# A change to a kernel

A Trainium2 kernel in Tile. Each change is traced through the code before it is run; then its result is given, and at the end why.

## The inputs

From the reference program:

~~~python
kernel_name = 'mk_gnn_ffn_d2_gnn_r16_4c6610'
~~~

The reference program's inputs, by name, type and shape:

~~~text
x: float32 [3125, 256]
src: int32 [103125]
dst: int32 [103125]
L0_gnn_W1: float32 [256, 256]
L0_gnn_al1: float32 [256]
L0_gnn_ar1: float32 [256]
L0_gnn_b1: float32 [256]
L0_gnn_W2: float32 [256, 256]
L0_gnn_al2: float32 [256]
L0_gnn_ar2: float32 [256]
L0_gnn_b2: float32 [256]
L0_gnn_W3: float32 [256, 256]
L0_gnn_al3: float32 [256]
L0_gnn_ar3: float32 [256]
L0_gnn_b3: float32 [256]
L0_ffn_gate_w: float32 [256, 16]
L0_ffn_gate_b: float32 [16]
L0_ffn_w1: float32 [16, 256, 512]
L0_ffn_w2: float32 [16, 256, 512]
L0_ffn_w3: float32 [16, 512, 256]
L1_gnn_W: float32 [256, 256]
L1_gnn_M: float32 [256, 256]
L1_ffn_W1: float32 [256, 1024]
L1_ffn_b1: float32 [1024]
L1_ffn_Wg: float32 [1024, 8]
L1_ffn_bg: float32 [8]
L1_ffn_Wd: float32 [8, 1024, 256]
L1_ffn_bd: float32 [8, 256]
~~~

## The kernel

This version passes the check below. Parts that the changes do not touch are left out, as marked.

~~~python
from contextlib import ExitStack
import math
import concourse.bass as bass
import concourse.tile as tile
from concourse import mybir
from concourse.bass import ds
from concourse.masks import make_identity
from concourse._compat import with_exitstack
F32 = mybir.dt.float32
F16 = mybir.dt.float16
BF16 = mybir.dt.bfloat16
I32 = mybir.dt.int32
# ... lines 13 to 15 left out
OP = mybir.AluOpType
# ... lines 17 to 19 left out
P = 128
N = 3125
NT = 25
LAST = N - (NT - 1) * P
NP = NT * P
D = 256
KD = D // P
# ... lines 27 to 34 left out
NX0, HID0 = 16, 512
NX1, HID1 = 8, 1024
EPS = 1e-5
CHUNK = 512
# ... lines 39 to 41 left out
    return bass.AP(tensor=ap.tensor, offset=ap.offset, ap=[[0, P], [1, n]])
def build_adjacency(tc, src, dst, ident, ct, neg):
    nc = tc.nc
    with tc.tile_pool(name="edges", bufs=1) as ep, \
# ... lines 46 to 52 left out
        nc.gpsimd.iota(iota_s, pattern=[[1, P]], base=0, channel_multiplier=0,
                       allow_small_or_imprecise_dtypes=True)
        iota_k = ep.tile([P, NT * W], F16, name="iota_k")
        nc.gpsimd.iota(iota_k, pattern=[[1, NT * W]], base=1, channel_multiplier=0,
                       allow_small_or_imprecise_dtypes=True)
# ... lines 58 to 60 left out
        with tc.tile_pool(name="eps", bufs=2, space=PSUM) as pp:
# ... lines 62 to 119 left out
             tc.tile_pool(name="acc", bufs=1, space=PSUM) as ap_, \
# ... lines 121 to 129 left out
                    acc = ap_.tile([P, 4, 512], F32, name="acc")
# ... lines 131 to 178 left out
        mv = one.tile([P, NT, 2], F32, name="mv")
        for t in range(NT):
            st = wp.tile([P, 6], F32, name="st")
            nc.vector.bn_stats(st, x[:, t])
            nc.vector.bn_aggr(mv[:, t], st)
        rstd = one.tile([P, NT], F32, name="rstd")
# ... lines 185 to 194 left out
    ps = pp.tile([P, D], F32, name="ps_m")
# ... lines 196 to 199 left out
    for j, to in enumerate((el, er)):
# ... lines 201 to 206 left out
    at = wp.tile([P, n, e], F32, name="fm_at")
    nc.vector.tensor_tensor(at, p, m[:, :, None].to_broadcast([P, n, e]), op=OP.is_equal)
    places = iota[:, None, :].to_broadcast([P, n, e])
    nc.vector.tensor_tensor(at, at, places, op=OP.mult)
# ... lines 211 to 280 left out
                    acc = op_.tile([P, D + 1], F32, name="acc")
# ... lines 282 to 304 left out
                    yT = wp.tile([P, KD, P], F32, name="yT")
# ... lines 306 to 342 left out
                a = ep.tile([P, KD, HID0], F32, name="w1")
                nc.sync.dma_start(a, w1[e].rearrange("(k p) h -> p k h", p=P))
                b = ep.tile([P, KD, HID0], F32, name="w2")
                nc.scalar.dma_start(b, w2[e].rearrange("(k p) h -> p k h", p=P))
                o = ep.tile([P, nh, D], F32, name="w3")
                nc.sync.dma_start(o, w3[e].rearrange("(k p) f -> p k f", p=P))
                for c, n in CHUNKS:
                    hid = hp.tile([P, nh, CHUNK], F32, name="hid")
# ... lines 351 to 390 left out
    nh = HID1 // P
# ... lines 392 to 404 left out
    row = cp.tile([nh, P], F32, name="t_b1r")
# ... lines 406 to 408 left out
        ps = pp.tile([P, nh], F32, name="ps_b1")
# ... lines 410 to 414 left out
    a, b1, g, gb, d, db, ones = weights
    nh = HID1 // P
# ... lines 417 to 430 left out
            pz = pg.tile([P, CHUNK // P, NX1], F32, name="ps_z")
# ... lines 432 to 452 left out
CAP0 = 512
EACH = 3
# ... lines 455 to 460 left out
ROW0 = D + 2
# ... lines 462 to 466 left out
    before = cp.tile([P, P], BF16, name="before")
    nc.gpsimd.memset(before, 1.0)
    nc.gpsimd.affine_select(before, before, pattern=[[1, P]], compare_op=OP.is_gt, fill=0.0, base=0,
                            channel_multiplier=-1)
    every = cp.tile([P, P], BF16, name="every")
    nc.gpsimd.memset(every, 1.0)
    return before, every
def table(nc, pool, behind, func):
    one = pool.tile([P, 1], F32, name="table")
    nc.scalar.activation(one, behind[:, 0:1], func, scale=0.0, bias=1.0)
def keep_warm(nc, ps, held, rows, times):
    for _ in range(times):
        nc.tensor.matmul(ps, held, rows, start=True, stop=True)
def independent(tc, group, made):
    tc.declare_no_dep(made.ins, group=group, reason="rows of different tokens")
    tc.add_to_no_dep_group(group, made.ins)
class Router:
    def __init__(self, tc, cp, ident, eps, iota, count, rows, sums, gate_w, gate_b, table):
        nc = self.nc = tc.nc
        self.table = table
        self.tc, self.ident, self.eps, self.iota, self.rows, self.sums = tc, ident, eps, iota, rows, sums
        self.before, self.every = count
# ... lines 489 to 501 left out
        nc.vector.tensor_scalar(self.off, self.real, -float(NX0 * NP), float(NX0 * NP), op0=OP.mult, op1=OP.add)
        self.pre = cp.tile([P, NT + 1, NX0], BF16, name="pre0")
        nc.gpsimd.memset(self.pre[:, 0], 0.0)
# ... lines 505 to 514 stand in the diff
        rstd = wp.tile([P, 2, n], F32, name="g_rstd")
        own = []
# ... lines 517 to 534 stand in the diff
                for k in range(KD):
                    nc.tensor.transpose(ps[:, k], row[:, k * P:(k + 1) * P], self.ident)
                xT = wp.tile([P, KD, P], F32, name="g_xT")
                nc.scalar.copy(xT, ps)
# ... lines 539 to 552 stand in the diff
            nc.vector.tensor_tensor(wt[:, 1], m2, wt[:, 0], op=OP.mult)
            sel = wp.tile([P, n, NX0], BF16, name="g_sel")
# ... lines 555 to 565 stand in the diff
            for j, hot in enumerate((hot1, hot2)):
                nc.vector.tensor_tensor(hot, hot, place, op=OP.mult)
# ... lines 568 to 570 left out
            for i, t in enumerate(tiles):
                other = rp.tile([P, ROW0], F32, name="row2")
                nc.scalar.copy(other[:, :D], own[i][:, :D])
                for j, row in enumerate((own[i], other)):
                    nc.gpsimd.tensor_copy(row[:, D:D + 1], self.node[:, t:t + 1])
                    nc.gpsimd.tensor_copy(row[:, D + 1:], wt[:, j, i:i + 1])
# ... lines 577 to 589 stand in the diff
        own = cp.tile([1, NX0], F32, name="more_own")
        nc.vector.tensor_scalar(own, total, float(EACH * P + SHARE), None, op0=OP.is_gt)
        nc.vector.scalar_tensor_tensor(end[:, 0, NX0:], total, float(EACH * P), own, op0=OP.is_gt, op1=OP.add)
# ... lines 593 to 595 left out
        table = self.table
        nc.vector.tensor_scalar(table[:, 2, 0:1], end[:, 4, 2 * NX0 - 1:], float(2 * BETWEEN), None, op0=OP.is_gt)
        slot = cp.tile([1, SUBS], F32, name="more_slot")
        nc.gpsimd.iota(slot, pattern=[[1, SUBS]], base=0, channel_multiplier=0, allow_small_or_imprecise_dtypes=True)
        last = cp.tile([1, SUBS], F32, name="more_last")
        nc.gpsimd.iota(last, pattern=[[0, SUBS // 2], [SHARE, 2]], base=NX0 * NP, channel_multiplier=0,
                       allow_small_or_imprecise_dtypes=True)
# ... lines 603 to 605 left out
        expert = cp.tile([1, SUBS], F32, name="more_expert")
# ... lines 607 to 610 left out
        nc.vector.tensor_reduce(skip, done, AX.X, OP.add)
        nc.vector.tensor_tensor(slot, slot, skip, op=OP.subtract)
# ... lines 613 to 618 stand in the diff
    nq = EACH
    with tc.tile_pool(name="rw", bufs=3) as ep, tc.tile_pool(name="rx", bufs=2) as xp, \
         tc.tile_pool(name="rs", bufs=2) as sp, tc.tile_pool(name="ry", bufs=3) as yp, \
         tc.tile_pool(name="rm", bufs=1) as mp, tc.tile_pool(name="rw3", bufs=2) as op_, \
         tc.tile_pool(name="rpt", bufs=2, space=PSUM) as tp, \
         tc.tile_pool(name="rp1", bufs=2, space=PSUM) as pp, \
# ... lines 625 to 631 stand in the diff
            for k in range(KD):
                ps = tp.tile([P, EACH * P], F32, name="ps_x")
                for q in range(nq):
                    nc.tensor.transpose(ps[:, q * P:(q + 1) * P], xs[:, q, k * P:(k + 1) * P], ident)
                nc.scalar.copy(xsT[:, k], ps)
            return xs, xsT
        def fetch(e, behind):
# ... lines 639 to 648 stand in the diff
            return a, b, o
        def first(xsT, a, b):
            hid = xp.tile([P, nh, EACH * P], F32, name="hid")
            for j in range(nh):
                p1 = pp.tile([P, EACH * P], F32, name="ps_h1")
                p2 = pp.tile([P, EACH * P], F32, name="ps_h2")
                for ps, w in ((p1, a), (p2, b)):
                    for k in range(KD):
                        nc.tensor.matmul(ps, w[:, k, j * P:(j + 1) * P], xsT[:, k], start=(k == 0),
                                         stop=(k == KD - 1))
                s = sp.tile([P, EACH * P], F32, name="silu")
                nc.scalar.activation(s, p1, AF.Silu)
                nc.vector.tensor_tensor(hid[:, j], s, p2, op=OP.mult)
            return hid, s
        def second(e, xs, hid, o, between=None):
            who = xp.tile([P, nq], I32, name="who")
            nc.gpsimd.tensor_copy(who, xs[:, :, D])
            for q in range(nq):
                if q == nq - 1 and between:
                    between()
                ps = po.tile([P, D], F32, name="ps_o")
                for j in range(nh):
                    nc.tensor.matmul(ps, hid[:, j, q * P:(q + 1) * P], o[:, j], start=(j == 0),
                                     stop=(j == nh - 1))
                y = yp.tile([P, D], F32, name="y")
                nc.vector.tensor_scalar(y, ps, xs[:, q, D + 1:D + 2], None, op0=OP.mult)
                independent(tc, f"sums{e}", nc.gpsimd.indirect_dma_start(
                    out=sums[:, :], out_offset=bass.IndirectOffsetOnAxis(ap=who[:, q:q + 1], axis=0),
                    in_=y, in_offset=None, bounds_check=NP + CAP0 - 1, oob_is_err=True, compute_op=OP.add))
# ... lines 678 to 697 left out
            ps = tp.tile([P, KD, P], F32, name="ps_x")
# ... lines 699 to 712 left out
            ps = tp.tile([P, nh, P], F32, name="ps_x")
# ... lines 714 to 718 left out
        def second_more(slot, xs, hid, own):
# ... lines 720 to 723 left out
            for half, *_ in own:
                y = yp.tile([P, D], F32, name="y")
                nc.vector.tensor_scalar(y[:SHARE], ps[half], xs[half, D + 1:D + 2], None, op0=OP.mult)
                who = yp.tile([P, 1], I32, name="who1")
                nc.gpsimd.tensor_copy(who[:SHARE], xs[half, D:D + 1])
# ... lines 729 to 739 stand in the diff
            more = [first_more((e - 3) // 2)] if e % 2 and 0 <= e - 3 < 2 * BETWEEN else []
            if e + 1 < NX0:
                turned = turn(e + 1)
# ... lines 743 to 745 left out
        keep_warm(nc, po.tile([P, D], F32, name="ps_o"), ident, hid[:, nh - 1, :D], 16)
# ... lines 747 to 757 left out
def routed_top1(tc, x, xnT, ident, iota, count, weights, rows, out, over):
    nc = tc.nc
    before, every = count
    (a, b1, (g, fold), gb), (d, bd) = weights
    nh = HID1 // P
    with tc.tile_pool(name="u1", bufs=1) as cp:
        first = cp.tile([P, NX1], F32, name="first")
        nc.gpsimd.iota(first, pattern=[[NP, NX1]], base=0, channel_multiplier=0,
                       allow_small_or_imprecise_dtypes=True)
        node = cp.tile([P, NT], F32, name="node")
        nc.gpsimd.iota(node, pattern=[[P, NT]], base=0, channel_multiplier=1,
                       allow_small_or_imprecise_dtypes=True)
# ... lines 770 to 775 left out
        pre = cp.tile([P, NT + 1, NX1], BF16, name="pre")
        nc.vector.memset(pre[:, 0], 0.0)
        table = cp.tile([1, 2, SLOTS], I32, name="table")
        warm = cp.tile([P, P], F32, name="warm")
        nc.gpsimd.memset(warm, 0.0)
        rest = cp.tile([1, 1], I32, name="rest")
# ... lines 782 to 806 left out
                ps = pg.tile([P, CHUNK // P, NX1], F32, name="ps_z")
# ... lines 808 to 813 left out
                sel = wp.tile([P, nt, NX1], BF16, name="sel")
# ... lines 815 to 825 left out
                to = wp.tile([P, nt], I32, name="to")
# ... lines 827 to 833 left out
                    row = rp.tile([P, ROW1], F32, name="row")
# ... lines 835 to 886 left out
                who = sp.tile([P, 1], I32, name="who")
# ... lines 888 to 912 left out
        def pools(stack, bufs):
            return [stack.enter_context(tc.tile_pool(name=name, bufs=b, **kw)) for name, b, kw in (
# ... lines 915 to 918 left out
        more = nc.values_load(rest[0:1, 0:1], min_val=0, max_val=1, skip_runtime_bounds_check_because="0 or 1")
        with tc.If(more > 0), ExitStack() as stack:
            slots(range(USUAL, SLOTS), pools(stack, 2))
PAIR = 2 * P
GROUPS = [(c, min(PAIR, N - c)) for c in range(0, N, PAIR)]
LIMIT = 60.0
# ... lines 925 to 930 stand in the diff
SOME = 6
ROW = D + 2
APART = 2
FEW = 2 * APART
# ... lines 935 to 937 left out
BATCH_OF = 4
BATCHES_OF = [(t, k, min(BATCH_OF, n - k)) for t, n in SLOTS_OF for k in range(0, n, BATCH_OF)]
RING = 5
# ... lines 941 to 947 left out
def attention_weights(tc, cp, one, layers, i, behind=None):
    nc = tc.nc
    w, al, ar, b = layers[i]
    we = cp.tile([P, KD, D + 2], F32, name="we")
    at = cp.tile([P, 2, D], F32, name="wa")
    bt = cp.tile([P, D], F32, name="wb")
    if behind is not None:
        for to in (we[:, 0], at[:, 0], at[:, 1], bt):
# ... lines 956 to 959 left out
    def products(behind=None):
# ... lines 961 to 972 left out
def block(big, d=D):
    return big.tile([P, NT * ROW], F32, name="big")[:, :NT * d].rearrange("p (t d) -> p t d", d=d)
class Sources:
    def __init__(self, tc, big, small):
        self.nc = tc.nc
        self.h = block(big, ROW)
        self.rho = self.h[:, :, D + 1]
        self.lr = small.tile([P, 2, NT], F32, name="lr")
        for to in (self.h[:, NT - 1], self.lr[:, :, NT - 1]):
            self.nc.gpsimd.memset(to, 0.0)
    def put(self, pp, t, r, xTs, w, at=()):
        self.keep(t, r, self.multiply(pp, r, xTs, w, at))
    def multiply(self, pp, r, xTs, w, at=()):
        nc, pss = self.nc, []
        for i, xT in enumerate(xTs):
            ps = at[i] if i < len(at) else pp.tile([P, D + 2], F32, name="ps_m")
# ... lines 989 to 992 left out
    def keep(self, t, r, pss):
        nc, n = self.nc, len(pss)
        for i, ps in enumerate(pss):
            nc.vector.tensor_scalar(self.lr[:r, :, t + i], ps[:r, D:], -HELD, HELD, op0=OP.max, op1=OP.min)
        nc.scalar.activation(self.h[:r, t:t + n, D], self.lr[:r, 0, t:t + n], AF.Exp, scale=0.2)
# ... lines 998 to 1004 stand in the diff
        top = cp.tile([P, 4], F32, name="top")
        x = block(big)
        with tc.tile_pool(name="dp", bufs=6) as pmp, tc.tile_pool(name="ds", bufs=2) as sp, \
             tc.tile_pool(name="dpa", bufs=2, space=PSUM) as ap_, \
             tc.tile_pool(name="dpm", bufs=2, space=PSUM) as pp:
            first = ExitStack()
# ... lines 1011 to 1013 left out
            we, bt, products = attention_weights(tc, wl, cp, layers, 0)
# ... lines 1015 to 1025 left out
            mv = small.tile([P, NT, 2], F32, name="mv")
            rstd = small.tile([P, 2, NT], F32, name="rstd")
            def statistics(t0, n):
                for t in range(t0, t0 + n):
                    st = sp.tile([P, 6], F32, name="st")
# ... lines 1031 to 1038 left out
            turned = ap_.tile([P, 2, CHUNK], F32, name="acc")
            made = ap_.tile([P, 2, CHUNK], F32, name="acc")
# ... lines 1041 to 1043 left out
            def turn(a):
                c, n = GROUPS[a]
                xTs = []
                for j, q in enumerate(range(0, n, P)):
                    t, r = (c + q) // P, min(P, n - q)
                    xn = sp.tile([P, D], F32, name=f"y{j}")
                    (nc.gpsimd if j else nc.vector).tensor_scalar(xn, x[:, t], mv[:, t, 0:1], rstd[:, 0, t:t + 1],
                                                                  op0=OP.subtract, op1=OP.mult)
                    to = turned[:, a % 2, j * D:(j + 1) * D]
                    for k in range(KD):
                        nc.tensor.transpose(to[:, k * P:(k + 1) * P], xn[:, k * P:(k + 1) * P], ident)
                    xT = sp.tile([P, KD, P], F32, name=f"yT{j}")
                    nc.scalar.copy(xT, to.rearrange("p (k r) -> p k r", k=KD))
                    xTs.append(xT[:, :, :r])
                return xTs
# ... lines 1059 to 1064 left out
            for a, (c, n) in enumerate(GROUPS):
# ... lines 1066 to 1070 left out
                if 2 * a == EARLY - 2:
                    spreads(EARLY, NT - EARLY)
                    locator.finish(0, pp, mv[:, NT - 1, 0:1])
                later = turn(a + 1) if a + 1 < len(GROUPS) else None
                now.put(pp, c // P, min(P, n), xTs, we, [made[:, a % 2, :D + 2]])
# ... lines 1076 to 1083 stand in the diff
                                        ident)
                tau = sp.tile([P, PAIR], F32, name="tau")
                nc.scalar.activation(tau[:, :n], ps[:, :n], AF.Exp, scale=-0.8)
                return tau
            def onward_steps(at, y, t, r, name, nxt, w, save):
                held = {}
                def turn():
                    ps = pp.tile([P, KD, P], F32, name="ps_m")
                    for k in range(KD):
                        nc.tensor.transpose(ps[:, k, :r], y()[:r, k * P:(k + 1) * P], ident[:r, :r])
                    yT = held["yT"] = sp.tile([P, KD, P], F32, name=name)
                    nc.scalar.activation(yT[:, :, :r], ps[:, :, :r], AF.Relu)
# ... lines 1096 to 1106 left out
            later = []
            tau_next = None
# ... lines 1109 to 1111 left out
            for i in range(3):
                last = i == 2
                bt_i = bt
                if last:
                    wp = third.enter_context(tc.tile_pool(name="ro", bufs=2))
# ... lines 1117 to 1124 stand in the diff
                    we_n, bt, products = attention_weights(tc, wl, cp, layers, i + 1, now.rho[:, NT - 1:])
                    products()
                apart_now, now_apart = i == 1, []
                if apart_now:
                    hold = ExitStack()
                    hp = hold.enter_context(tc.tile_pool(name="hp", bufs=1))
                    raws[0] = hp
                    hq = hold.enter_context(tc.tile_pool(name="hq", bufs=1, space=PSUM))
                    def finished(t, acc, b=bt_i, nxt=nxt, w=we_n):
# ... lines 1134 to 1137 left out
                        soon.extend(onward_steps(now_step[0] + 1, lambda: acc, t, P, "yT1", nxt, w, None))
                    now_apart += apart.events(finished)
# ... lines 1140 to 1153 stand in the diff
                        for q, t, r in tiles:
                            xi = sp.tile([P, D], F32, name=f"y{q // P}")
                            nc.sync.dma_start(xi[:r], x_in[t * P:t * P + r])
                            nc.gpsimd.tensor_tensor(xi[:r], xi[:r], bt_i[:r], op=OP.add)
                            rest.append(xi)
# ... lines 1159 to 1168 stand in the diff
                            locator.find(FIND.index((a, s)) + 1, kp, tau[:, 0:1])
                        later.sort(key=lambda e: e[0])
                        while later and later[0][0] <= s:
# ... lines 1172 to 1182 left out
                        else:
                            of = (s + FEW) % NT if last and a == 0 else s
                            pm = pmp.tile([P, PAIR], F32, name="pm")
                            nc.vector.scalar_tensor_tensor(pm[:, :n], tau[:, :n], now.rho[:, of:of + 1],
                                                           edges[:, of, :n], op0=OP.max, op1=OP.mult)
# ... lines 1188 to 1193 stand in the diff
                            prepare[a, s]()
                        if apart_now and (a, s) == (APART, BEGIN):
                            apart.begin(hp, hq, pp, now.lr)
# ... lines 1197 to 1203 left out
                        if s == 2 and fills:
                            for e in empties:
                                nc.gpsimd.tensor_scalar(e, tau[:, 0:1], 0.0, None, op0=OP.mult)
                        if s % 8 == 2 and fills:
                            fills.pop(0)()
# ... lines 1209 to 1215 stand in the diff
                        if r0 <= P // 2:
                            both = sp.tile([P, D], F32, name="y1")
                            nc.scalar.copy(both[:r0], acc[P // 2:P // 2 + r0, 0, :D])
                            nc.scalar.copy(col[:r0, 1:], acc[P // 2:P // 2 + r0, 0, D:D + 1])
                            nc.vector.tensor_tensor(both[:r0], acc[:r0, 0, :D], both[:r0], op=OP.add)
                            nc.vector.tensor_tensor(col[:r0, 1:], weight, col[:r0, 1:], op=OP.add)
                            weight, acc = col[:r0, 1:], both[:, None]
                        nc.vector.tensor_scalar(col[:r0, :nt], weight, 1e-30, None, op0=OP.max)
# ... lines 1224 to 1230 stand in the diff
                                to, add = y[:r], b[:r]
# ... lines 1232 to 1242 stand in the diff
                            for k in range(KD):
                                nc.tensor.transpose(ps[:, k, :r], rest[j][:r, k * P:(k + 1) * P], ident[:r, :r])
                            yT = sp.tile([P, KD, P], F32, name=f"yT{j}")
# ... lines 1246 to 1263 left out
                if apart_now:
                    hold.close()
                nc.vector.tensor_reduce(top[:, i:i + 1], now.lr, AX.XY, OP.max, apply_absolute_value=True)
# ... lines 1267 to 1272 stand in the diff
            most = cp.tile([4, 1], F32, name="most")
            nc.vector.tensor_reduce(most, ps, AX.X, OP.max)
            ps = pp.tile([1, 4], F32, name="ps_m")
# ... lines 1276 to 1282 stand in the diff
        st = wp.tile([P, 6], F32, name="n_st")
        nc.vector.bn_stats(st, x[:, t0 + i])
        nc.vector.bn_aggr(mv[:, i], st)
    rstd = wp.tile([P, n], F32, name="n_rstd")
# ... lines 1287 to 1291 left out
        ps = pp.tile([P, KD, P], F32, name="ps_n")
# ... lines 1293 to 1295 left out
def dense_sum(tc, x, xnT, counts, ws, wm, ident, eps, total):
    nc = tc.nc
    with tc.tile_pool(name="s1", bufs=1) as cp, tc.tile_pool(name="sb", bufs=4) as bp, \
         tc.tile_pool(name="sy", bufs=2) as yp, \
         tc.tile_pool(name="spm", bufs=2, space=PSUM) as mp, tc.tile_pool(name="spo", bufs=2, space=PSUM) as po, \
         tc.tile_pool(name="spt", bufs=2, space=PSUM) as tp:
        seen = cp.tile([P, NT * len(GROUPS)], F32, name="seen")
        msg = cp.tile([P, NT, 2, D], F32R, name="msg")
        for t0, n in PIECES:
            normalised(nc, yp, tp, x, t0, n, xnT, ident, eps)
            for t in range(t0, t0 + n):
                ps = mp.tile([P, D], F32, name="ps_m")
# ... lines 1308 to 1311 left out
        later = []
# ... lines 1313 to 1316 left out
            acc = po.tile([P, 2, 2, D], F32, name="acc")
# ... lines 1318 to 1338 left out
        row = cp.tile([P, 1], F32, name="seen_row")
# ... lines 1340 to 1342 left out
        ps = mp.tile([1, 1], F32, name="ps_m")
        nc.tensor.matmul(ps, row, ones, start=True, stop=True)
# ... lines 1345 to 1348 left out
def hidden_weights(nc, cp, w1, b1, wg, bg, behind):
    nh = HID1 // P
    a = cp.tile([P, KD, HID1], F32, name="t_w1")
    nc.gpsimd.tensor_copy(a[:, 0, 0:1], behind)
    nc.sync.dma_start(a, w1.rearrange("(k p) f -> p k f", p=P))
    g = cp.tile([P, nh, QUAD], F32, name="t_wg")
    nc.gpsimd.memset(g, 0.0)
    nc.gpsimd.tensor_copy(g[:, 0, 0:1], behind)
    nc.sync.dma_start(g[:, :, :NX1], wg.rearrange("(k p) e -> p k e", p=P))
    gb = cp.tile([P, NX1], F32, name="t_bg")
    nc.gpsimd.tensor_copy(gb[:, 0:1], behind)
    nc.sync.dma_start(gb, spread(bg, NX1))
    fold = cp.tile([P, NX1], F32, name="t_fold")
    nc.gpsimd.memset(fold, 0.0)
    for q in range(0, P, QUAD):
        nc.gpsimd.affine_select(fold, fold, pattern=[[-1, NX1]], compare_op=OP.not_equal, fill=1.0, base=-q,
                                channel_multiplier=1)
    col = cp.tile([P, nh], F32, name="t_b1")
    nc.gpsimd.tensor_copy(col[:, 0:1], behind)
    nc.sync.dma_start(col, b1.rearrange("(k p) -> p k", p=P))
    return a, col, (g, fold), gb
# ... lines 1370 to 1393 left out
        self.ident = ident
# ... lines 1395 to 1488 left out
    def __init__(self, tc, cp, op, at, counts):
        nc = self.nc = tc.nc
        self.low, self.low32, self.key, self.op, self.counts = at.low, at.low32, at.key, op, counts
        self.iota_s = cp.tile([P, P], F16, name="iota_s")
        nc.gpsimd.iota(self.iota_s, pattern=[[1, P]], base=0, channel_multiplier=0,
                       allow_small_or_imprecise_dtypes=True)
        self.iota_k = cp.tile([P, KP], F16, name="iota_k")
        nc.gpsimd.iota(self.iota_k, pattern=[[1, KP]], base=1, channel_multiplier=0,
                       allow_small_or_imprecise_dtypes=True)
        self.made = {}
        end = GROUPS[-1][1]
        nc.gpsimd.memset(counts_of(counts, len(GROUPS) - 1)[:, :, end:end + end % 2], 0.0)
# ... lines 1501 to 1553 left out
    def __init__(self, tc, cp, dram, locator, before, every, ident, top):
        nc = self.nc = tc.nc
        self.cp, self.dram, self.locator, self.ident, self.top = cp, dram, locator, ident, top
        self.before, self.every = before, every
        self.ends = cp.tile([P, FEW + 1, 2], F32, name="ends")
        self.key = cp.tile([P, FEW], F32, name="heavy_key")
        self.width = sum(n for _, n in SLOTS_OF)
        self.who = cp.tile([P, self.width], I32, name="apart_who")
        self.table = dram.tile([N, ROW], F32, name="apart_rows")
# ... lines 1563 to 1657 left out
    def fetch(self, b):
        nc = self.nc
        row = self.hp.tile([P, BATCH_OF, ROW], F32, name="apart_row", bufs=RING)
        q = sum(m for _, _, m in BATCHES_OF[:b])
        for j in range(BATCHES_OF[b][2]):
            nc.gpsimd.indirect_dma_start(
                out=row[:, j], out_offset=None, in_=self.table[:, :],
                in_offset=bass.IndirectOffsetOnAxis(ap=self.who[:, q + j:q + j + 1], axis=0))
        self.ring[b] = row
# ... lines 1667 to 1727 left out
def routed(ctx: ExitStack, tc: tile.TileContext, i: dict, out: bass.AP, over):
    nc = tc.nc
    const = ctx.enter_context(tc.tile_pool(name="const", bufs=1))
    dram = ctx.enter_context(tc.tile_pool(name="dram", bufs=1, space=DRAM))
    ident, eps, iota = constants(tc, const)
    count = counters(tc, const)
    rows0 = dram.tile([NX0 * NP + P, ROW0], F32, name="rows0")
    rows = dram.tile([NX1 * NP + P, ROW1], F32, name="rows1")
    sums = dram.tile([NP + CAP0, D], F32, name="sums0")
    layers = [[i[f"L0_gnn_{n}{j}"] for n in ("W", "al", "ar", "b")] for j in (1, 2, 3)]
    big = ctx.enter_context(tc.tile_pool(name="big", bufs=2))
    early = ctx.enter_context(tc.tile_pool(name="early", bufs=1))
# ... lines 1740 to 1754 stand in the diff
    weights = hidden, output_weights(nc, late, *(i["L1_ffn_" + n] for n in ("Wd", "bd")))
    routed_top1(tc, x, xnT, ident, iota[:, NX0 - NX1:], count, weights, rows, out, over[:, 1:2])
def load_nodes(nc, x, x_in, first=0, end=NT):
# ... lines 1758 to 1776 left out
def general(ctx: ExitStack, tc: tile.TileContext, i: dict, out: bass.AP):
    nc = tc.nc
    const = ctx.enter_context(tc.tile_pool(name="gen", bufs=1))
# ... lines 1780 to 1828 left out
~~~

## The check

Each version is built for the chip and then run in the instruction-level simulator with its race detector on. The run must end, and the outputs must be finite and agree with the reference within bounds. A version can fail by a data race, a semaphore race, a deadlock, NaN or inf, wrong values, a read of memory that it has not written, or a refusal by the build. The simulator fills memory that was never written with NaN and refuses most reads of bytes that still belong to an earlier tile. Tile gives a tile its slot at its first write; tiles of one tag take their slots in the order in which the code first writes them, while other ready work may be reordered; a deadlock over slots is found when the kernel is built.

## Change 1, to the kernel above

~~~diff
--- before.py
+++ after.py
@@ -505,10 +505,19 @@
         self.first = cp.tile([P, NX0], F32, name="first0")
         nc.gpsimd.iota(self.first, pattern=[[NP, NX0]], base=0, channel_multiplier=0,
                        allow_small_or_imprecise_dtypes=True)
+        self.sent = 0
+        self.bump = cp.tile([P, 1], F32, name="bump")
         self.node = cp.tile([P, NT], F32, name="node0")
         nc.gpsimd.iota(self.node, pattern=[[P, NT]], base=0, channel_multiplier=1,
                        allow_small_or_imprecise_dtypes=True)
-    def group(self, wp, rp, pp, x, t0, n):
+    def reserve(self, pp):
+        nc = self.nc
+        ps = pp.tile([P, 1], F32, name="ps_z")
+        nc.tensor.matmul(ps, self.every, self.pre[:, self.sent, 0:1], start=True, stop=True)
+        nc.vector.tensor_scalar(self.bump, ps, -1.0, float(EACH * P), op0=OP.mult, op1=OP.add)
+        nc.vector.tensor_scalar(self.bump, self.bump, 0.0, None, op0=OP.max)
+        nc.vector.tensor_tensor(self.first[:, 0:1], self.first[:, 0:1], self.bump, op=OP.add)
+    def group(self, wp, rp, pp, x, t0, n, apart=False, before_last=False):
         tc, nc = self.tc, self.nc
         tiles = range(t0, t0 + n)
         mv = wp.tile([P, n, 2], F32, name="g_mv")
@@ -517,18 +526,19 @@
         def norm():
             for i, t in enumerate(tiles):
                 st = wp.tile([P, 6], F32, name="g_st")
-                nc.vector.bn_stats(st, x[:, t])
+                nc.vector.bn_stats(st, x[:, i])
                 nc.vector.bn_aggr(mv[:, i], st)
             nc.scalar.activation(rstd[:, 1], mv[:, :, 1], AF.Sqrt, bias=self.eps)
-            table(nc, wp, rstd[:, 1], AF.Exp)
+            if not apart:
+                table(nc, wp, rstd[:, 1], AF.Exp)
             nc.vector.reciprocal(rstd[:, 0], rstd[:, 1])
-            nc.sync.dma_start(self.sums[t0 * P:(t0 + n) * P].rearrange("(t p) f -> p t f", p=P), x[:, t0:t0 + n])
+            nc.sync.dma_start(self.sums[t0 * P:(t0 + n) * P].rearrange("(t p) f -> p t f", p=P), x[:, :n])
         z = wp.tile([P, n, NX0], F32, name="g_z")
         def gate():
             pz = pp.tile([P, n, NX0], F32, name="ps_z")
             for i, t in enumerate(tiles):
                 row = rp.tile([P, ROW0], F32, name="row")
-                nc.vector.tensor_scalar(row[:, :D], x[:, t], mv[:, i, 0:1], rstd[:, 0, i:i + 1], op0=OP.subtract,
+                nc.vector.tensor_scalar(row[:, :D], x[:, i], mv[:, i, 0:1], rstd[:, 0, i:i + 1], op0=OP.subtract,
                                         op1=OP.mult)
                 own.append(row)
                 ps = pp.tile([P, KD, P], F32, name="ps_x")
@@ -539,14 +549,15 @@
                 for k in range(KD):
                     nc.tensor.matmul(pz[:, i], xT[:, k], self.gw[:, k], start=(k == 0), stop=(k == KD - 1))
             nc.vector.tensor_tensor(z, pz, self.gb[:, None, :].to_broadcast([P, n, NX0]), op=OP.add)
-        def send():
+        chosen = []
+        def choose():
             m1, hot1 = first_max(nc, wp, z, n, NX0, self.iota)
             nc.vector.scalar_tensor_tensor(z, hot1, -BIG, z, op0=OP.mult, op1=OP.add)
             m2, hot2 = first_max(nc, wp, z, n, NX0, self.iota)
             wt = wp.tile([P, 2, n], F32, name="g_wt")
             nc.vector.tensor_tensor(m2, m2, m1, op=OP.subtract)
             nc.scalar.activation(m2, m2, AF.Exp)
-            if t0 + n == NT - 1:
+            if before_last:
                 table(nc, wp, m2, AF.Sqrt)
             nc.vector.tensor_scalar(wt[:, 0], m2, 1.0, None, op0=OP.add)
             nc.vector.reciprocal(wt[:, 0], wt[:, 0])
@@ -555,11 +566,16 @@
             both = wp.tile([P, n, NX0], F32, name="g_both")
             nc.vector.tensor_tensor(both, hot1, hot2, op=OP.add)
             nc.vector.tensor_tensor(sel, both, self.real[:, t0:t0 + n, None].to_broadcast([P, n, NX0]), op=OP.mult)
-            for i, t in enumerate(tiles):
-                nc.vector.tensor_tensor(self.pre[:, t + 1], self.pre[:, t], sel[:, i], op=OP.add)
+            k = self.sent
+            self.sent += n
+            for i in range(n):
+                nc.vector.tensor_tensor(self.pre[:, k + i + 1], self.pre[:, k + i], sel[:, i], op=OP.add)
+            chosen.extend((hot1, hot2, wt, sel, k))
+        def send():
+            hot1, hot2, wt, sel, k = chosen
             rank = pp.tile([P, n, NX0], F32, name="ps_z")
             nc.tensor.matmul(rank, self.before, sel, start=True, stop=False)
-            nc.tensor.matmul(rank, self.every, self.pre[:, t0:t0 + n], start=False, stop=True)
+            nc.tensor.matmul(rank, self.every, self.pre[:, k:k + n], start=False, stop=True)
             place = wp.tile([P, n, NX0], F32, name="g_place")
             nc.vector.tensor_tensor(place, rank, self.first[:, None, :].to_broadcast([P, n, NX0]), op=OP.add)
             to = wp.tile([P, 2, n], I32, name="g_to")
@@ -577,13 +593,15 @@
                     independent(tc, "rows0", nc.gpsimd.indirect_dma_start(
                         out=self.rows[:, :], out_offset=bass.IndirectOffsetOnAxis(ap=to[:, j, i:i + 1], axis=0),
                         in_=row, in_offset=None, bounds_check=NX0 * NP - 1, oob_is_err=False))
-        return norm, gate, send
+        return norm, gate, choose, send
     def finish(self, cp, pp, over):
         nc = self.nc
         total = pp.tile([1, NX0], F32, name="ps_z")
         nc.tensor.matmul(total, self.every[:, 0:1], self.pre[:, NT], start=True, stop=True)
-        nc.scalar.copy(self.pre[0:1, 0], total)
-        keep_warm(nc, pp.tile([P, (NT + 1) * NX0], F32, name="ps_x"), self.every, self.pre.rearrange("p t e -> p (t e)"), 32)
+        places = cp.tile([1, NX0], F32, name="more_total")
+        nc.vector.tensor_copy(places, total)
+        nc.vector.tensor_tensor(places[:, 0:1], places[:, 0:1], self.bump[0:1], op=OP.add)
+        total = places
         nc.vector.tensor_reduce(over, total, AX.X, OP.max)
         end = cp.tile([1, 5, 2 * NX0], F32, name="more_end")
         nc.vector.memset(end, 0.0)
@@ -613,6 +631,52 @@
         nc.vector.tensor_scalar(slot, slot, float(SHARE), float(EACH * P), op0=OP.mult, op1=OP.add)
         nc.vector.scalar_tensor_tensor(slot, expert, float(NP), slot, op0=OP.mult, op1=OP.add)
         nc.vector.tensor_tensor(table[:, 1], slot, last, op=OP.min)
+class FirstExpert:
+    def __init__(self, tc, room, wp, ident, rows, sums, w1, w2, w3):
+        nc = self.nc = tc.nc
+        self.tc, self.wp, self.ident, self.rows, self.sums = tc, wp, ident, rows, sums
+        nh = HID0 // P
+        parts = [KD * HID0, KD * HID0, nh * D, EACH * ROW0, KD * EACH * P, nh * EACH * P, EACH]
+        at = [sum(parts[:k]) for k in range(len(parts) + 1)]
+        a, b, o, xs, xsT, hid, who = (room[:, at[k]:at[k + 1]] for k in range(len(parts)))
+        self.a, self.b = (to.rearrange("p (k h) -> p k h", k=KD) for to in (a, b))
+        self.o = o.rearrange("p (k f) -> p k f", k=nh)
+        self.xs = xs.rearrange("p (q f) -> p q f", q=EACH)
+        self.xsT = xsT.rearrange("p (k r) -> p k r", k=KD)
+        self.hid = hid.rearrange("p (j r) -> p j r", j=nh)
+        self.who = who.bitcast(I32)
+        for to, w in ((self.a, w1), (self.b, w2), (self.o, w3)):
+            nc.sync.dma_start(to, w[0].rearrange("(k p) h -> p k h", p=P))
+    def load(self):
+        self.nc.sync.dma_start(self.xs, self.rows[:EACH * P].rearrange("(q p) f -> p q f", p=P))
+    def turn(self, pp):
+        nc = self.nc
+        for q in range(EACH):
+            ps = pp.tile([P, KD, P], F32, name="ps_m")
+            for k in range(KD):
+                nc.tensor.transpose(ps[:, k], self.xs[:, q, k * P:(k + 1) * P], self.ident)
+            nc.scalar.copy(self.xsT[:, :, q * P:(q + 1) * P], ps)
+        nc.gpsimd.tensor_copy(self.who, self.xs[:, :, D])
+    def first(self, ap_, j, u):
+        nc = self.nc
+        if u == 0:
+            self.ps = ap_.tile([P, 2, CHUNK], F32, name="acc")
+        for k in range(KD):
+            nc.tensor.matmul(self.ps[:, u, :EACH * P], (self.a, self.b)[u][:, k, j * P:(j + 1) * P], self.xsT[:, k],
+                             start=(k == 0), stop=(k == KD - 1))
+        if u:
+            nc.scalar.activation(self.hid[:, j], self.ps[:, 0, :EACH * P], AF.Silu)
+            nc.vector.tensor_tensor(self.hid[:, j], self.hid[:, j], self.ps[:, 1, :EACH * P], op=OP.mult)
+    def second(self, pp, q):
+        nc, nh = self.nc, HID0 // P
+        ps = pp.tile([P, D], F32, name="ps_m")
+        for j in range(nh):
+            nc.tensor.matmul(ps, self.hid[:, j, q * P:(q + 1) * P], self.o[:, j], start=(j == 0), stop=(j == nh - 1))
+        y = self.wp.tile([P, D], F32, name=f"yT{q % 2}")
+        nc.vector.tensor_scalar(y, ps, self.xs[:, q, D + 1:D + 2], None, op0=OP.mult)
+        independent(self.tc, "sums0", nc.gpsimd.indirect_dma_start(
+            out=self.sums[:, :], out_offset=bass.IndirectOffsetOnAxis(ap=self.who[:, q:q + 1], axis=0),
+            in_=y, in_offset=None, bounds_check=NP + CAP0 - 1, oob_is_err=True, compute_op=OP.add))
 def routed_experts(tc, x, room, ident, rows, sums, places, w1, w2, w3, load):
     nc = tc.nc
     nh = HID0 // P
@@ -625,7 +689,7 @@
          tc.tile_pool(name="rp2", bufs=2, space=PSUM) as po:
         def turn(e):
             xs = xp.tile([P, nq, ROW0], F32, name="xs")
-            for q, n in ((0, nq),) if e else ((0, 1), (1, 1), (2, nq - 2)):
+            for q, n in ((0, nq),) if e > 1 else ((0, 1), (1, 1), (2, nq - 2)):
                 at = e * NP + q * P
                 nc.sync.dma_start(xs[:, q:q + n], rows[at:at + n * P].rearrange("(q p) f -> p q f", p=P))
             xsT = xp.tile([P, KD, EACH * P], F32, name="xsT")
@@ -639,10 +703,10 @@
             a = ep.tile([P, KD, HID0], F32, name="w1")
             b = ep.tile([P, KD, HID0], F32, name="w2")
             o = op_.tile([P, nh, D], F32, name="w3")
-            if 0 < e < 3:
+            if 1 < e < 4:
                 for to in (a, b, o):
                     nc.gpsimd.tensor_copy(to[:, 0, 0:1], behind)
-            dma = (nc.sync if 0 < e < 3 else nc.scalar).dma_start
+            dma = (nc.sync if e < 4 else nc.scalar).dma_start
             dma(a, w1[e].rearrange("(k p) h -> p k h", p=P))
             dma(b, w2[e].rearrange("(k p) h -> p k h", p=P))
             dma(o, w3[e].rearrange("(k p) f -> p k f", p=P))
@@ -729,11 +793,12 @@
                 nc.gpsimd.indirect_dma_start(
                     out=sums[:, :], out_offset=bass.IndirectOffsetOnAxis(ap=who[:SHARE], axis=0), in_=y[:SHARE],
                     in_offset=None, bounds_check=NP + CAP0 - 1, oob_is_err=True, compute_op=OP.add)
-        turned = turn(0)
+        weights = fetch(1, None)
+        turned = turn(1)
         behind = turned[1][:, 0, 0:1]
-        for e in range(NX0):
-            a, b, o = fetch(e, behind)
-            if e == 2:
+        for e in range(1, NX0):
+            a, b, o = weights if e == 1 else fetch(e, behind)
+            if e == 3:
                 load(behind)
             xs, xsT = turned
             hid, s = first(xsT, a, b)
@@ -925,6 +990,9 @@
 WARM = 24
 FIND = [(0, 2), (1, 12), (3, 4), (4, 16)]
 FINISH = [(0, 20), (2, 16), (4, 4), (5, 16)]
+PARTS_OF = [(a, c, n) for a, (c, n) in enumerate(GROUPS)]
+LATE = 2
+LAST_PARTS = PARTS_OF[:10] + PARTS_OF[12:] + PARTS_OF[10:11] + [(11, 11 * PAIR + q, P) for q in (0, P)]
 TERMS = 18
 EARLIER = 16
 EARLY = 8
@@ -998,7 +1066,8 @@
         nc.scalar.activation(self.rho[:r, t:t + n], self.lr[:r, 0, t:t + n], AF.Exp, scale=0.8)
         for i, ps in enumerate(pss):
             nc.scalar.activation(self.h[:r, t + i, :D], ps[:r, :D], AF.Copy, scale=self.h[:r, t + i, D:D + 1])
-def dense_attention(tc, dram, counts, x_in, big, ident, eps, layers, src, dst, rows, high, make_router, over, count):
+def dense_attention(tc, dram, counts, x_in, big, ident, eps, layers, src, dst, rows, high, make_router, over, count,
+                    make_first, during):
     nc = tc.nc
     with tc.tile_pool(name="dw", bufs=1) as cp, tc.tile_pool(name="dwl", bufs=2) as wl, \
          tc.tile_pool(name="dsm", bufs=2) as small:
@@ -1076,8 +1145,8 @@
                 xTs = later
                 for pair in pairs_now:
                     counter.add(kp, pair)
-            def terms(now, a):
-                c, n = GROUPS[a]
+            def terms(now, part):
+                c, n = part[1:3]
                 ps = pp.tile([P, PAIR], F32, name="ps_m")
                 for q in range(0, n, P):
                     nc.tensor.transpose(ps[:, q:q + P], now.lr[:, 1, (c + q) // P:(c + q) // P + 1].to_broadcast([P, P]),
@@ -1117,8 +1186,7 @@
                     rp = third.enter_context(tc.tile_pool(name="ror", bufs=4))
                     zp = third.enter_context(tc.tile_pool(name="rop", bufs=1, space=PSUM))
                     router = make_router(third.enter_context(tc.tile_pool(name="roc", bufs=1)))
-                    y_out = block(big)
-                    nc.gpsimd.memset(y_out[:, NT - 1], 0.0)
+                    expert = make_first(block(big, ROW).rearrange("p t d -> p (t d)"), sp)
                     nxt, we_n = None, None
                 else:
                     nxt = Sources(tc, big, small)
@@ -1140,14 +1208,17 @@
                 order = ExitStack()
                 if apart_now:
                     order.enter_context(tc.manual_schedule())
-                for a, (c, n) in enumerate(GROUPS):
-                    if apart_now and a < APART:
-                        continue
+                parts = LAST_PARTS if last else PARTS_OF[APART:] if apart_now else PARTS_OF
+                for at, (a, c, n) in enumerate(parts):
                     tiles = [(q, (c + q) // P, min(P, n - q)) for q in range(0, n, P)]
+                    following = parts[at + 1:at + 2]
+                    short = bool(following) and following[0][2] <= P // 2
                     edges = counts_of(counts, a)
+                    if c > GROUPS[a][0]:
+                        edges = edges[:, :, c - GROUPS[a][0]:]
                     ahead = list(pairs[a + 1]) if i == 0 and a + 1 < len(GROUPS) else []
                     ready = []
-                    tau = tau_next or terms(now, a)
+                    tau = tau_next or terms(now, parts[at])
                     acc = ap_.tile([P, 2, CHUNK], F32, name="acc")
                     rest = []
                     if last:
@@ -1159,10 +1230,10 @@
                     for s in range(NT):
                         now_step[0] = (a - APART) * NT + s
                         if s == (EARLIER if apart_now else TERMS):
-                            if a + 1 < len(GROUPS):
-                                tau_next = terms(now, a + 1)
+                            if following:
+                                tau_next = terms(now, following[0])
                             else:
-                                tau_next = None if last else terms(nxt, 0 if apart_now else APART)
+                                tau_next = None if last else terms(nxt, PARTS_OF[0 if apart_now else APART])
                         if i == 0 and (a, s) in FINISH:
                             locator.finish(FINISH.index((a, s)) + 1, pp)
                         if i == 0 and (a, s) in FIND:
@@ -1188,6 +1259,8 @@
                             for j, (q, t, r) in enumerate(tiles):
                                 nc.tensor.matmul(acc[:r, j, :D + 1], pm[:, q:q + r], now.h[:, of, :D + 1], start=(s == 0),
                                                  stop=(s == NT - 1))
+                        if last and (a, s) == (2, 0):
+                            during(expert.a[:, 0, 0:1])
                         while ready and ready[0][0] <= s:
                             counter.add(kp, ready.pop(0)[1])
                         if i == 0 and (a, s) in prepare:
@@ -1209,7 +1282,11 @@
                         if ahead and s % 3 == 0:
                             counter.make(ahead[0], ACT_OH, tau[:, 0:1] if a == 0 and s < 6 else None)
                             ready.append((s + 2, ahead.pop(0)))
-                    def divide(tiles=tiles, acc=acc, rest=rest, b=bt_i, last=last):
+                    if last:
+                        y_out = wl.tile([P, KD, D + 2], F32, name="we")[:, :, :D]
+                        if n <= P // 2:
+                            nc.gpsimd.memset(y_out[:, 0], 0.0)
+                    def divide(tiles=tiles, acc=acc, rest=rest, b=bt_i, last=last, y_out=y_out if last else None):
                         col = sp.tile([P, 2], F32, name="col")
                         nt, r0 = len(tiles), tiles[0][2]
                         weight = acc[:r0, :nt, D]
@@ -1224,7 +1301,7 @@
                         nc.vector.reciprocal(col[:r0, :nt], col[:r0, :nt])
                         for j, (q, t, r) in enumerate(tiles):
                             if last:
-                                to, add = y_out[:r, t], rest[j][:r]
+                                to, add = y_out[:r, j], rest[j][:r]
                             else:
                                 y = sp.tile([P, D], F32, name=f"y{j}")
                                 rest.append(y)
@@ -1232,11 +1309,21 @@
                             nc.vector.scalar_tensor_tensor(to, acc[:r, j, :D], col[:r, j:j + 1], add, op0=OP.mult,
                                                            op1=OP.add)
                     later = [(at - NT, what) for at, what in later]
-                    sooner = 2 if a == len(GROUPS) - 2 else 5 if i == 0 and a == len(GROUPS) - 1 else 0
-                    later.append((8 - sooner, divide))
-                    if last:
-                        norm, gate, send = router.group(wp, rp, zp, y_out, tiles[0][1], len(tiles))
-                        later += [(9 - sooner, norm), (11 - sooner, gate), (14 - sooner, send)]
+                    sooner = 2 if short else 5 if i == 0 and a == len(GROUPS) - 1 else 0
+                    if last and following:
+                        norm, gate, choose, send = router.group(wp, rp, zp, y_out, tiles[0][1], len(tiles),
+                                                                before_last=len(parts) - at == 2)
+                        more = NT if short else 0
+                        if len(parts) - at == 2:
+                            sooner = 4
+                        later += [(8 - sooner, divide), (9 - sooner + more, norm), (11 - sooner + more, gate),
+                                  (14 - sooner + more, choose), (14 - sooner + more, send)]
+                        if len(parts) - at == LATE + 1:
+                            later += [(14, lambda: router.reserve(zp)), (14, expert.load)]
+                    elif last:
+                        norm, gate, choose, send = router.group(wp, rp, zp, y_out, tiles[0][1], len(tiles), apart=True)
+                    else:
+                        later.append((8 - sooner, divide))
                     for j, (q, t, r) in enumerate(tiles if not last else []):
                         def onward(j=j, t=t, r=r, rest=rest, nxt=nxt, w=we_n, save=(i == 0)):
                             ps = pp.tile([P, KD, P], F32, name="ps_m")
@@ -1267,6 +1354,23 @@
                 now = nxt
             for _, what in later:
                 what()
+            with tc.manual_schedule():
+                expert.turn(pp)
+                divide()
+                expert.first(ap_, 0, 0)
+                norm()
+                expert.first(ap_, 0, 1)
+                expert.first(ap_, 1, 0)
+                gate()
+                expert.first(ap_, 1, 1)
+                expert.first(ap_, 2, 0)
+                choose()
+                expert.first(ap_, 2, 1)
+                expert.first(ap_, 3, 0)
+                send()
+                expert.first(ap_, 3, 1)
+                for q in range(EACH):
+                    expert.second(pp, q)
             router.finish(wp, zp, over)
             ps = pp.tile([4, P], F32, name="ps_m")
             nc.tensor.transpose(ps, top, ident)
@@ -1276,7 +1380,6 @@
             nc.tensor.transpose(ps, most, ident[:4, :4])
             nc.vector.tensor_reduce(high, ps, AX.X, OP.max)
             third.close()
-    return y_out
 def normalised(nc, wp, pp, x, t0, n, xnT, ident, eps):
     mv = wp.tile([P, n, 2], F32, name="n_mv")
     for i in range(n):
@@ -1740,15 +1843,20 @@
     more = early.tile([1, 3, SUBS], I32, name="more")
     with tc.tile_pool(name="counts", bufs=1) as kp:
         counts = kp.tile([P, NT * ((len(GROUPS) - 1) * PAIR + 64)], U8, name="counts")
-        x = dense_attention(tc, dram, counts, i["x"], big, ident, eps, layers, i["src"], i["dst"], (rows0, rows),
-                            over[:, 3:4], lambda cp: Router(tc, cp, ident, eps, iota, count, rows0, sums,
-                                                            i["L0_ffn_gate_w"], i["L0_ffn_gate_b"], more), over[:, 0:1], count)
+        experts = tuple(i["L0_ffn_" + n] for n in ("w1", "w2", "w3"))
+        hidden = []
+        def during(behind):
+            hidden.extend(hidden_weights(nc, early, *(i["L1_ffn_" + n] for n in ("W1", "b1", "Wg", "bg")), behind))
+        dense_attention(tc, dram, counts, i["x"], big, ident, eps, layers, i["src"], i["dst"], (rows0, rows),
+                        over[:, 3:4], lambda cp: Router(tc, cp, ident, eps, iota, count, rows0, sums,
+                                                        i["L0_ffn_gate_w"], i["L0_ffn_gate_b"], more), over[:, 0:1], count,
+                        lambda room, wp: FirstExpert(tc, room, wp, ident, rows0, sums, *experts), during)
         with tc.tile_pool(name="s0", bufs=1) as sp:
             ws, wm = (sp.tile([P, KD, D], F32, name="s_" + n) for n in "WM")
-            hidden = hidden_weights(nc, early, *(i["L1_ffn_" + n] for n in ("W1", "b1", "Wg", "bg")), x[:, 0, 0:1])
             room = block(big).rearrange("p t d -> p (t d)")
             xnT = room.rearrange("p (k n) -> p k n", k=KD)
-            routed_experts(tc, x, room, ident, rows0, sums, more, *(i["L0_ffn_" + n] for n in ("w1", "w2", "w3")),
+            x = block(big)
+            routed_experts(tc, x, room, ident, rows0, sums, more, *experts,
                            lambda behind: [two_halves(nc, to, i["L1_gnn_" + n], behind) for to, n in ((ws, "W"), (wm, "M"))])
             dense_sum(tc, x, xnT, counts, ws, wm, ident, eps, over[:, 2:3])
     late = ctx.enter_context(tc.tile_pool(name="late", bufs=1))
~~~

### Trace

1. The hunks, in order.
- Router gains `sent`, `bump` [P,1] and `reserve` (PSUM tag `ps_z`).
- `group` indexes x by i, writes `sums` from `x[:, :n]`, splits `send` into `choose` and `send`, and indexes `pre` by `sent`.
- `finish` drops `keep_warm` and adds `more_total`.
- `FirstExpert` lives in a `big` slot and uses `acc`, `ps_m`, `yT0`/`yT1`, `rows` and `sums`.
- `routed_experts` starts at e=1, with `weights` fetched first.
- `LAST_PARTS` replaces the group order in layer 2; `terms` takes a part; `edges` gets an offset; `y_out` comes from tag `we`.
- Events are delayed through `later`; a manual tail follows them.
- `hidden_weights` moves into `during`; `x` becomes a fresh `block(big)`.

2. Part order. `GROUPS` has 13 entries: 0 to 11 have n=256, and 12 has c=3072, n=53. `LAST_PARTS` is 0..9, 12, 10, (11,2816,128), (11,2944,128), so 14 parts. The tiles are 0..19, 24, 20, 21, 22, 23: each of the 25 appears once. For c=2944, `edges[:, :, 128:]` pairs with `pm[:, :128]`, q=0 and t=23. For c=2816, t=22 and the first 128 columns are used. `terms` transposes column c//P, giving the same tile. `following` supplies the next tau, and the last part sets None. Indices agree.

3. Is `pre` consistent with the new order? `choose` takes k = sent and adds n: 0, 2, ..., 18, then k=20 with n=1 (tile 24), k=21 with n=2, k=23, k=24. The final write goes to `pre[:, 25]`, which `finish` reads as `self.pre[:, NT]`. `send` ranks with `pre[:, k:k+n]`. `real` is still indexed by t0, so tile 24's padding is masked. Every slice is written before it is read, since the choose calls follow that order if the events do.

4. Event times. At part index 9, `short` is true (the next n is 53), so sooner=2 and more=25: divide 6, norm 32, gate 34, choose 37, send 37. After one subtraction of NT the last four are 7, 9, 12, 12, running in index 11's loop. Index 10's events are 8, 9, 11, 14, 14 in that same loop. Sorting gives norm9, divide10, gate9, norm10, gate10, choose9, send9, choose10, send10. The order of `sent` holds. Index 11 gives 8, 9, 11, 14, 14, then `reserve` and `load` at 14; the sort is on the key only and Python's sort is stable, so they come last. Index 12 has sooner=4: 4, 5, 7, 10, 10 in the final loop. Nothing is left over for the final drain.

5. Can overlapping groups exhaust slots? Around gate9 and gate10, tag `row` holds 2+1 tiles against bufs=4. `g_z` holds two, `g_mv` and `g_rstd` at most two each, against bufs=2. The hot tiles belong to choose9 and end at send9, before choose10. `ps_z` (bufs=1) is consumed within gate by the add into z. No cycle there.

6. `y_out` on tag `we`, bufs=2. Index 9 takes slot A, index 10 slot B with a gpsimd memset at the end of its loop, and index 11 slot A again, first written by divide11 in index 12's loop. The readers norm9 and gate9 finish in index 11's loop at steps 7 and 9, earlier in code. Index 8's readers in slot B end at step 11 of index 9, before the memset. The layer weights in `we` are last read by layer 1's onward steps, early in part 0, while divide0 first writes in part 1. For n=53 the memset covers all 128 partitions before divide writes 53 rows, so `bn_stats`, the transposes and the `sums` DMA read written bytes.

7. FirstExpert's room: 1024+1024+1024+774+768+1536+3 = 6153 floats, against 25*258 = 6450. It fits. `w1[0]`, `w2[0]` and `w3[0]` are loaded at the start of layer 2; the slot is the one layer 1's h leaves, since layer 2's h holds the other. `who` is written by gpsimd from SBUF to SBUF, which is legal. `hid` is written by Silu out of PSUM, then multiplied in place with one PSUM input; the Trainium skill's PSUM page limits VectorE to one such tensor, and this has one.

8. Does `load` read settled rows? `expert.load` reads `rows[:384]` after the scatters of 23 tiles. The `rows0` group frees the scatters from each other only, and the load is not in it. A late scatter must not place an expert-0 token below 384: `reserve` computes count from `every` times `pre[:, 23, 0:1]`, and bump = max(384 - count, 0). With count=360, bump is 24 and the next rank 360 goes to 384. With count=400, bump is 0 and late ranks start at 400. Places 360..383 keep whatever the table started with; the initialising lines are left out, and other experts with under 384 tokens rely on the same rows.

9. `finish` must count those shifted places. `places[:, 0:1] += bump[0:1]`: 360+24+30 late gives 414, above 384, so the extra-share logic covers 384..413. With no late token the value is 384 and `is_gt` stays false. The old copy into `pre[0:1, 0]` fed `keep_warm`, which is gone too; lines 593 to 595 are left out and show no reader.

10. PSUM in the tail. `acc` is 2 banks times 2, `ps_m` 2, and `ps_z` plus `ps_x` 2: 8 banks, unchanged. `first` writes 384 floats in each of two banks, under the 512 limit on the PSUM page. At `first(0,0)` the last part's acc holds one slot and index 12's has been divided, so the other is free. `first(1,0)` needs the last part's slot, and `divide()` precedes it. `first(2,0)` needs j=0's, whose Silu and multiply come after `first(0,1)`, earlier in code. The manual order closes without a cycle.

11. In the tail, each engine's order is: turn, divide, norm, gate, choose, send, second. Do the accumulating DMAs run into the row writes of `sums`? norm's write for tile 23 is before `second` in code and outside group `sums0`, so its dependency stays. Experts 1 to 15 use groups `sums1` and on, so they still follow expert 0. The y tiles on `yT0`/`yT1` are 256 floats, the same bytes as [KD,P].

12. `routed_experts`: fetch(1, None) touches no `behind`, because 1 < e is false. turn(1) reads rows from 3200. `turned`, `fetch` and the `more` schedule (odd e from 3) line up with e from 1. All later uses of `a, b, o` are bound.

13. Does anyone read the fresh `x` unwritten? Its old pre-read `x[:, 0, 0:1]` now uses `expert.a[:, 0, 0:1]`, loaded before. The reload of x from `sums` would lie in lines 747 to 757, left out; no printed line reads x before that. The results accumulate only in `sums`, so the old x could not hold them either. `hidden` is a list of four and unpacks as before; its pool `early` stays open.

14. Space growth is `bump` and `more_total`, a few hundred bytes at most; the total cannot be formed.

15. Weighing: the riskiest new access is `expert.load` of the first 384 rows amid later scatters, closed by `reserve` shifting `first` and by the tracked order on `rows`. No printed line yields a fault; the residue is left-out lines and space. The forecast is that the version passes.

Verdict before the run: it passes the check (chance of passing: 75 in 100).

### Result

The version passed the check. It also gave the right result on a Trainium2 chip.

## Why change 1 passed

A near version read memory that it had not written, or went out of bounds:

~~~text
RuntimeError: Attempt to read data for sbuf tensor we_10223 (id: 1826) accessed memory that's uninitialized
~~~

From that version to this one:

~~~diff
--- before.py
+++ after.py
@@ -1316,5 +1316,5 @@
                         more = NT if short else 0
                         if len(parts) - at == 2:
-                            more = -3
+                            sooner = 4
                         later += [(8 - sooner, divide), (9 - sooner + more, norm), (11 - sooner + more, gate),
                                   (14 - sooner + more, choose), (14 - sooner + more, send)]
~~~

The easiest place to break is the order of the deferred work. `later.sort(key=lambda e: e[0])` orders the callables by number, so the `divide` that fills `y_out` must sort before the `norm` that reads it through `bn_stats(st, x[:, i])`.

For the part where `len(parts) - at == 2` (c=2816, n=128), `short` is false. With `sooner = 4` and `more = 0` the keys are divide 4, norm 5, gate 7, choose 10 and send 10. The writer comes first.

The near version has `more = -3` there, with `sooner` at 0. That gives divide 8, norm 6, gate 8, choose 11 and send 11. `norm` is issued at step 6 of the last part's loop, two steps before `divide` writes that tile. Its `bn_stats` and its DMA into `sums` read a fresh `we` tile. The message names `we_10223` as uninitialized, and `y_out` is a tile of that tag. It does not name the reading instruction, which is likely one of these two.

The rule comes from the code and the message: Tile orders conflicting accesses to a tile as the code issues them, so a read issued before its only writer gets no dependency on it. `sooner` moves all five events together; `more` moves four of them relative to `divide`, later when it is `NT` and earlier when it is -3.

The trace in hindsight. The forecast was right. Step 4 decided it: its keys recount correctly, 4, 5, 7, 10, 10 for index 12, and 7, 9, 12, 12 against 8, 9, 11, 14, 14 for indices 9 and 10. It never said that `divide` must precede `norm`, and step 15 ranked `expert.load` as the riskiest access instead. The pass settles the space in step 14, the unseen starting rows in step 8, the left-out lines in step 9 and the left-out reload of x in step 13, for these inputs. The near run shows nothing about `reserve`.

To carry over. When deferred callables are sorted by a computed key and an offset is changed for one case, compute every key for that case and check that the callable writing a tile still sorts before each one that reads it.
